# Gated branch for the first four pairs held in PSUM and joined to the residual row mix by accumulation

A Trainium2 kernel in raw Bass, reviewed for correctness before it was run.

## The reference

~~~python
import numpy as np
import jax
import jax.numpy as jnp
def _softmax(x, axis=-1):
    return jax.nn.softmax(x, axis=axis)
def _gelu(x):
    return jax.nn.gelu(x, approximate=True)
def _silu(x):
    return jax.nn.silu(x)
def _sigmoid(x):
    return jax.nn.sigmoid(x)
def _layernorm(x, axis=-1, eps=1e-05):
    m = jnp.mean(x, axis=axis, keepdims=True)
    v = jnp.var(x, axis=axis, keepdims=True)
    return (x - m) / jnp.sqrt(v + eps)
def _scatter_add(tgt, idx, src, axis=0):
    return tgt.at[idx].add(src)
def _segment_sum(src, seg, n):
    return jax.ops.segment_sum(src, seg, n)
kernel_name = 'mk_flamingo_gated_d1_seqx_r8_5a0d71'
def setup_inputs(seed: int=0):
    np.random.seed(seed)
    _w = jnp.asarray
    def _rec_inputs():
        import jax
        import jax.numpy as jnp
        _rk = jax.random.key(seed)
        x = 7.22e-05 + 1 * jax.random.normal(jax.random.fold_in(_rk, 1), (32, 64, 512), jnp.float32)
        _lenS = 64 - jax.random.randint(jax.random.fold_in(_rk, 7), (32,), 0, max(1, 64 // 4) + 1, jnp.int32)
        _lenS2 = 64 - jax.random.randint(jax.random.fold_in(_rk, 8), (32,), 0, max(1, 64 // 4) + 1, jnp.int32)
        _ctx_4096P = jax.random.normal(jax.random.fold_in(_rk, 11), (32, 16, 512), jnp.float32)
        _ctx_4096c = jax.random.dirichlet(jax.random.fold_in(_rk, 511), 0.3 * jnp.ones((16,), jnp.float32), (32, 64))
        _ctx_4096t = jnp.einsum('bsk,bkd->bsd', _ctx_4096c, _ctx_4096P)
        _ctx_4096t = _ctx_4096t * jax.lax.rsqrt(jnp.mean(jnp.square(_ctx_4096t)) + 1e-12) * 0.953939
        ctx_4096 = 4.13588e-05 + 0.999923 * (_ctx_4096t + 0.3 * jax.random.normal(jax.random.fold_in(_rk, 611), (32, 64, 512), jnp.float32))
        _g = jax.random.normal(jax.random.fold_in(_rk, 9001), (2, 1), jnp.float32)
        _g = jnp.sign(_g) * jnp.maximum(jnp.abs(_g), 1.0) + (_g == 0) * 1.0
        g_xattn = _g[0]
        g_ffn = _g[1]
        return (x, ctx_4096, g_xattn, g_ffn)
    x, ctx_4096, g_xattn, g_ffn = _rec_inputs()
    def _L0_xattn_setup():
        import jax, jax.numpy as jnp
        import numpy as np
        HEADS = 8
        WINDOW = 16
        def _pointwise(W, b, t):
            return jnp.einsum('oc,bct->bot', W, t) + b[None, :, None]
        key = jax.random.key(seed)
        ks = jax.random.split(key, 10)
        B, C, T = (4, 64, 512)
        s = 0.02
        return {'x': jax.random.normal(ks[0], (B, C, T), jnp.float32), 'cond': jax.random.normal(ks[1], (B, C, T), jnp.float32), 'Wq': jax.random.normal(ks[2], (C, C), jnp.float32) * s, 'bq': jnp.zeros((C,), jnp.float32), 'Wk': jax.random.normal(ks[3], (C, C), jnp.float32) * s, 'bk': jnp.zeros((C,), jnp.float32), 'Wv': jax.random.normal(ks[4], (C, C), jnp.float32) * s, 'bv': jnp.zeros((C,), jnp.float32), 'Wo': jax.random.normal(ks[5], (C, C), jnp.float32) * s, 'bo': jnp.zeros((C,), jnp.float32)}
    _L0_xattn_all = _L0_xattn_setup()
    _L0_xattn_in = {k: v for k, v in _L0_xattn_all.items() if k in ('Wq', 'bq', 'Wk', 'bk', 'Wv', 'bv', 'Wo', 'bo')}
    del _L0_xattn_all
    def _L0_ffn_setup():
        import jax, jax.numpy as jnp
        import numpy as np
        N_STREAMS = 4
        DIM = 128
        SINKHORN_ITERS = 50
        SINKHORN_TAU = 0.1
        RMS_EPS = 1.1920929e-07
        def sinkhorn_log(logits, num_iters=SINKHORN_ITERS, tau=SINKHORN_TAU):
            Z = logits / tau
            u0 = jnp.zeros(Z.shape[:-1], Z.dtype)
            v0 = jnp.zeros_like(u0)
            def step(carry, _):
                u, v = carry
                u = -jax.nn.logsumexp(Z + v[..., None, :], axis=-1)
                v = -jax.nn.logsumexp(Z + u[..., :, None], axis=-2)
                return ((u, v), None)
            (u, v), _ = jax.lax.scan(step, (u0, v0), None, length=num_iters)
            return jnp.exp(Z + u[..., :, None] + v[..., None, :])
        key = jax.random.key(seed)
        ks = jax.random.split(key, 6)
        B, T = (4, 256)
        n, C = (N_STREAMS, DIM)
        wd = n * C
        x = jax.random.normal(ks[0], (B, T, wd), dtype=jnp.float32)
        W_res = 0.01 * jax.random.normal(ks[1], (n * n, wd), dtype=jnp.float32)
        W_pre = 0.01 * jax.random.normal(ks[2], (n, wd), dtype=jnp.float32)
        W_post = 0.01 * jax.random.normal(ks[3], (n, wd), dtype=jnp.float32)
        H_res_base = jnp.full((n, n), -0.5, dtype=jnp.float32)
        H_res_base = H_res_base.at[jnp.arange(n), jnp.arange(n)].set(0.0)
        H_pre_base = jnp.zeros((n,), dtype=jnp.float32).at[0].set(1.0)
        H_post_base = jnp.zeros((n,), dtype=jnp.float32)
        gate = jnp.array([5.0], dtype=jnp.float32)
        W_branch = 1.0 / np.sqrt(C) * jax.random.normal(ks[4], (C, C), dtype=jnp.float32)
        return {'x': x, 'W_res': W_res, 'W_pre': W_pre, 'W_post': W_post, 'H_res_base': H_res_base, 'H_pre_base': H_pre_base, 'H_post_base': H_post_base, 'gate': gate, 'W_branch': W_branch}
    _L0_ffn_all = _L0_ffn_setup()
    _L0_ffn_in = {k: v for k, v in _L0_ffn_all.items() if k in ('W_res', 'W_pre', 'W_post', 'H_res_base', 'H_pre_base', 'H_post_base', 'gate', 'W_branch')}
    del _L0_ffn_all
    return {'x': x, 'ctx_4096': ctx_4096, 'g_xattn': g_xattn, 'g_ffn': g_ffn, 'L0_xattn_Wq': _L0_xattn_in['Wq'], 'L0_xattn_bq': _L0_xattn_in['bq'], 'L0_xattn_Wk': _L0_xattn_in['Wk'], 'L0_xattn_bk': _L0_xattn_in['bk'], 'L0_xattn_Wv': _L0_xattn_in['Wv'], 'L0_xattn_bv': _L0_xattn_in['bv'], 'L0_xattn_Wo': _L0_xattn_in['Wo'], 'L0_xattn_bo': _L0_xattn_in['bo'], 'L0_ffn_W_res': _L0_ffn_in['W_res'], 'L0_ffn_W_pre': _L0_ffn_in['W_pre'], 'L0_ffn_W_post': _L0_ffn_in['W_post'], 'L0_ffn_H_res_base': _L0_ffn_in['H_res_base'], 'L0_ffn_H_pre_base': _L0_ffn_in['H_pre_base'], 'L0_ffn_H_post_base': _L0_ffn_in['H_post_base'], 'L0_ffn_gate': _L0_ffn_in['gate'], 'L0_ffn_W_branch': _L0_ffn_in['W_branch']}
def reference(x, ctx_4096, g_xattn, g_ffn, L0_xattn_Wq, L0_xattn_bq, L0_xattn_Wk, L0_xattn_bk, L0_xattn_Wv, L0_xattn_bv, L0_xattn_Wo, L0_xattn_bo, L0_ffn_W_res, L0_ffn_W_pre, L0_ffn_W_post, L0_ffn_H_res_base, L0_ffn_H_pre_base, L0_ffn_H_post_base, L0_ffn_gate, L0_ffn_W_branch):
    import jax
    import jax.numpy as jnp
    def _L0_xattn_ref(x, cond, Wq, bq, Wk, bk, Wv, bv, Wo, bo):
        import jax, jax.numpy as jnp
        import numpy as np
        HEADS = 8
        WINDOW = 16
        def _pointwise(W, b, t):
            return jnp.einsum('oc,bct->bot', W, t) + b[None, :, None]
        B, C, T = x.shape
        H, W = (HEADS, WINDOW)
        hd = C // H
        scale = hd ** (-0.5)
        pad_left = W // 2
        pad_right = W - pad_left - 1
        q = _pointwise(Wq, bq, x)
        k = _pointwise(Wk, bk, cond)
        v = _pointwise(Wv, bv, cond)
        k = jnp.pad(k, ((0, 0), (0, 0), (pad_left, pad_right)))
        v = jnp.pad(v, ((0, 0), (0, 0), (pad_left, pad_right)))
        idx = jnp.arange(T)[:, None] + jnp.arange(W)[None, :]
        k_win = k[:, :, idx].reshape(B, H, hd, T, W)
        v_win = v[:, :, idx].reshape(B, H, hd, T, W)
        qh = q.reshape(B, H, hd, T)
        dots = jnp.einsum('bhdt,bhdtw->bhtw', qh, k_win) * scale
        attn = jax.nn.softmax(dots, axis=-1)
        out = jnp.einsum('bhtw,bhdtw->bhdt', attn, v_win)
        out = out.reshape(B, C, T)
        return _pointwise(Wo, bo, out)
    def _L0_ffn_ref(x, W_res, W_pre, W_post, H_res_base, H_pre_base, H_post_base, gate, W_branch):
        import jax, jax.numpy as jnp
        import numpy as np
        N_STREAMS = 4
        DIM = 128
        SINKHORN_ITERS = 50
        SINKHORN_TAU = 0.1
        RMS_EPS = 1.1920929e-07
        def sinkhorn_log(logits, num_iters=SINKHORN_ITERS, tau=SINKHORN_TAU):
            Z = logits / tau
            u0 = jnp.zeros(Z.shape[:-1], Z.dtype)
            v0 = jnp.zeros_like(u0)
            def step(carry, _):
                u, v = carry
                u = -jax.nn.logsumexp(Z + v[..., None, :], axis=-1)
                v = -jax.nn.logsumexp(Z + u[..., :, None], axis=-2)
                return ((u, v), None)
            (u, v), _ = jax.lax.scan(step, (u0, v0), None, length=num_iters)
            return jnp.exp(Z + u[..., :, None] + v[..., None, :])
        B, T, nC = x.shape
        n = N_STREAMS
        C = nC // n
        x_norm = x * jax.lax.rsqrt(jnp.mean(x * x, axis=-1, keepdims=True) + RMS_EPS)
        H_res_logits = (x_norm @ W_res.T).reshape(B, T, n, n) + H_res_base
        H_pre_logits = x_norm @ W_pre.T + H_pre_base
        H_post_logits = x_norm @ W_post.T + H_post_base
        H_res = sinkhorn_log(H_res_logits)
        H_pre = jax.nn.softmax(H_pre_logits, axis=-1)
        H_post = jax.nn.softmax(H_post_logits, axis=-1)
        g = jax.nn.sigmoid(gate)[0]
        I = jnp.eye(n, dtype=H_res.dtype)
        H_res = (1.0 - g) * I + g * H_res
        x_streams = x.reshape(B, T, n, C)
        x_pre = jnp.einsum('btnc,btn->btc', x_streams, H_pre)
        y = x_pre @ W_branch
        x_mixed = jnp.einsum('btij,btjc->btic', H_res, x_streams)
        y_distributed = jnp.einsum('btc,btn->btnc', y, H_post)
        return (x_mixed + y_distributed).reshape(B, T, nC)
    x = x + jnp.tanh(g_xattn[0]) * _L0_xattn_ref(_layernorm(x, axis=-1), ctx_4096, L0_xattn_Wq, L0_xattn_bq, L0_xattn_Wk, L0_xattn_bk, L0_xattn_Wv, L0_xattn_bv, L0_xattn_Wo, L0_xattn_bo)
    x = x + jnp.tanh(g_ffn[0]) * _L0_ffn_ref(_layernorm(x, axis=-1), L0_ffn_W_res, L0_ffn_W_pre, L0_ffn_W_post, L0_ffn_H_res_base, L0_ffn_H_pre_base, L0_ffn_H_post_base, L0_ffn_gate, L0_ffn_W_branch)
    return x
_drawn_inputs = setup_inputs
def setup_inputs(seed=0):
    import zlib
    import numpy as np
    out = dict(_drawn_inputs(seed))
    spreads = {'L0_xattn_bq': (0.0, 0.8),
     'L0_xattn_bk': (0.0, 2.0),
     'L0_xattn_bv': (0.0, 0.642),
     'L0_xattn_bo': (0.0, 0.1),
     'L0_ffn_H_post_base': (0.0, 0.335)}
    factors = {'ctx_4096': 8.0, 'L0_xattn_Wq': 8.0, 'L0_xattn_Wk': 8.0, 'L0_xattn_Wv': 8.0}
    for name, (base, spread) in spreads.items():
        noise = np.random.default_rng([zlib.crc32(name.encode()), seed]).standard_normal(out[name].shape)
        drawn = base * np.exp(spread * noise) if base else spread * noise
        out[name] = jnp.asarray(drawn.astype(out[name].dtype))
    for name, factor in factors.items():
        out[name] = (out[name] * factor).astype(out[name].dtype)
    return out
~~~

## The kernel before

This version passed the check below.

Parts that the change does not touch are left out, as marked.

~~~python
from contextlib import ExitStack
import numpy as np
import concourse.bass as bass
from concourse import mybir
F32 = mybir.dt.float32
BF16 = mybir.dt.bfloat16
ALU = mybir.AluOpType
ACT = mybir.ActivationFunctionType
AX = mybir.AxisListType
P = 128
B, C, T = 32, 64, 512
HEADS, WINDOW = 8, 16
HD = C // HEADS
SCALE = float(HD) ** -0.5
PAD = WINDOW // 2
U, V = 4, 4
TB = 32
NTB = T // TB
KW = 48
NBLK = NTB + 1
TP = NBLK * TB
VW = TB + 1
PAIRS = B // 2
GT = 4
NG = NTB // GT
GROUPS = PAIRS * NG
NS, DIM = 4, 128
NTOK = B * C
TILES = NTOK * NS // P
QT = P // TB
NLOG = NS * NS + 2 * NS
NG1 = NS + 1
ITERS = 50
TAU = 0.1
LN_EPS = 1e-5
RMS_EPS = 1.1920929e-07
NEG = -1e30
LIFT = 2.0 ** 100
LN_LIFT = 100 * float(np.log(2.0))
C_BQ, C_BK, C_BV, C_BO, C_GX, C_GF, C_GATE, C_BASE = 0, 1, 2, 3, 4, 5, 6, 7
NSMALL = C_BASE + NLOG
K_ID, K_MASK, K_TOK, K_HEAD = 0, P, P + KW, 2 * P + KW
NCONST = K_HEAD + V
NPICK = NS * P + 2 * (NS - 1)
HALVES = 2 * (ITERS - 1)
STREAMS = 3
UNROLL = 7
assert (ITERS - 1) % UNROLL == 0
class Step:
    def __init__(self, i, c, per=2):
        self.i, self.c, self.per, self.fixed = i, c, per, isinstance(i, int)
    def at(self, off):
        return Step(self.i, self.c + off, self.per)
    def exists(self):
        return not self.fixed or 0 <= self.p < PAIRS
    @property
    def p(self):
        return self.i * self.per + self.c
    @property
    def b(self):
        return self.c % 2
    @property
    def uses(self):
        return self.i * (self.per // 2) + (self.c // 2 + 1)
class Group:
    def __init__(self, step, g):
        self.step, self.g = step.at(g // NG), g % NG
    def at(self, off):
# ... lines 69 to 77 left out
def build(nc, x, ctxin, small, consts, pick_rows, w4, wl, wb, out, xn_dram):
    with ExitStack() as ctx:
        def sb(name, shape, dt=F32):
            return ctx.enter_context(nc.sbuf_tensor(name, shape, dt))
        def pb(name, shape):
            return ctx.enter_context(nc.psum_tensor(name, shape, F32))
        def sem(name):
            return ctx.enter_context(nc.semaphore(name))
# ... lines 86 to 91 left out
        wl_sb = sb("wl_sb", [P, NS, NLOG])
        wb_sb = sb("wb_sb", [P, DIM])
        ident = consts_sb[:, K_ID:K_ID + P]
        head_mask = consts_sb[:, K_HEAD:K_HEAD + V]
# ... lines 96 to 133 left out
        NZERO = 13
# ... lines 135 to 147 left out
        xt_mm, xt_ev, l_mm, l_ev, z_mm, z_ev = (sem(s) for s in ("xt_mm", "xt_ev", "l_mm", "l_ev", "z_mm", "z_ev"))
        def settle(eng):
            eng.sem_inc(settled, 1)
        def run_pairs(eng, program, after_first=lambda: None):
            program(Step(-1, 0))
            after_first()
# ... lines 154 to 160 left out
            for i in (PAIRS // 2 - 1, PAIRS // 2):
                for c in range(2):
                    program(Step(i, c))
            program(Step(PAIRS // 2 + 1, 0))
        def row(t, s):
            return t[:, bass.ds(s.p, 1), :].rearrange("p a n -> p (a n)")
        x_pair = x.rearrange("(q b) c t -> q (b c) t", b=2)
        ctx_pair = ctxin.rearrange("(q b) c t -> q (b c) t", b=2)
        xn_pair = xn_dram.rearrange("(q r) n -> q r n", r=P)
        xn_tile = xn_dram.rearrange("(q t r) (j n) -> q (r j) t n", t=QT, r=TB, j=NS)
        def pick(ap, s):
            return ap[bass.ds(s.p, 1)].rearrange("a r n -> (a r) n")
        def pick_tile(ap, s):
            return ap[bass.ds(s.p, 1)].rearrange("a r t n -> (a r) t n")
        hbd = [sb(f"hbd{b}", [P, QT, TB, NS]) for b in range(2)]
        gbd = [sb(f"gbd{b}", [P, QT, TB, NS]) for b in range(2)]
        h_tok = sb("h_tok", [P, PAIRS, NS, NS])
        g_tok = sb("g_tok", [P, PAIRS, NS, NG1])
        h_row = sb("h_row", [P, QT, PAIRS, NS])
        g_row = sb("g_row", [P, QT, PAIRS, NG1])
        tok = sb("tok", [P, 8, PAIRS])
        gates = sb("gates", [P, PAIRS, 2, NS])
# ... lines 183 to 189 left out
        pick_ld, g_mv, g_row_rdy, h_mv, h_row_rdy = (sem(s) for s in ("pick_ld", "g_mv", "g_row_rdy", "h_mv", "h_row_rdy"))
        red, lnd, rec, mul = ([sem(f"{s}{k}") for k in range(STREAMS)] for s in ("red", "lnd", "rec", "mul"))
        xr_all_ld, out_st = sem("xr_all_ld"), sem("out_st")
        g_rdy, gz_mm, gz_ev, y_rdy = sem("g_rdy"), sem("gz_mm"), sem("gz_ev"), sem("y_rdy")
        h_rdy, hx_mm, out_rdy = sem2("h_rdy"), sem("hx_mm"), sem("out_rdy")
        cuts = [PAIRS * k // STREAMS for k in range(STREAMS + 1)]
        streams = [slice(cuts[k], cuts[k + 1]) for k in range(STREAMS)]
        whole = slice(0, PAIRS)
        def over_j(t, g):
            return t[:, g].unsqueeze(3).broadcast_to([P, g.stop - g.start, NS, NS])
        def over_i(t, g):
            return t[:, g].unsqueeze(2).broadcast_to([P, g.stop - g.start, NS, NS])
        def cols(t, g):
            return t[:, g].rearrange("p a i j -> p a j i")
        def flat(t):
            return t[:].rearrange("p a b -> p (a b)") if len(t.shape) == 3 else t[:].rearrange("p a b c -> p (a b c)")
        out_rows = out.rearrange("b c n -> (b c) n").rearrange("(q t r) (j n) -> q (r j) t n", t=QT, r=TB, j=NS)
        m_ps = [s_ps[0][:, 0, :], s_ps[1][:, 0, :], s_ps[0][:, 1, :], s_ps[1][:, 1, :]]
        h_bd = hbd + gbd
        tok_mask = consts_sb[:, K_TOK:K_TOK + P].rearrange("p (t i) -> p t i", i=NS).unsqueeze(1)\
            .broadcast_to([P, QT, TB, NS])
        def run_mix(eng, program, per=2):
            for c in range(per):
                program(Step(0, c, per))
            with eng.Fori(1, PAIRS // per) as i:
                for c in range(per):
                    program(Step(i, c, per))
        def of_pair(t, s, cols):
            return t[:, :, bass.ds(s.p, 1), cols].rearrange("p t a k -> p t (a k)")
        def own_token(t, s):
            return of_pair(t, s, slice(0, NS)).unsqueeze(2).broadcast_to([P, QT, TB, NS])
        def tiles(t):
            return t.rearrange("p (t n) -> p t n", t=QT)
        def refine_and_apply(eng, s, mv, ln, step, src, dst, done):
            var, y, t = mv[:, 1:2], ln[:, 1:2], ln[:, 2:3]
            settle(eng)
            eng.tensor_scalar(t, var, LN_EPS, y, ALU.add, ALU.mult).then_inc(step, 1)
            eng.wait_ge(step, s.p * 3 + 1)
            settle(eng)
            eng.tensor_scalar(ln[:, 3:4], t, y, -0.5, ALU.mult, ALU.mult).then_inc(step, 1)
            eng.wait_ge(step, s.p * 3 + 2)
            settle(eng)
            eng.tensor_scalar(t, ln[:, 3:4], 1.5, y, ALU.add, ALU.mult).then_inc(step, 1)
            eng.wait_ge(step, s.p * 3 + 3)
            settle(eng)
            eng.tensor_scalar(dst, src, mv[:, 0:1], t, ALU.subtract, ALU.mult).then_inc(done, 1)
        def normalise_input(eng, s2):
            eng.wait_ge(y1, s2.p + 1)
            if s2.at(-2).exists():
                eng.wait_ge(q_mm, s2.p - 1)
            refine_and_apply(eng, s2, mv1[s2.b], ln1[s2.b], nw1, x_in[s2.b][:], xn[s2.b][:], xn_rdy)
        with nc.Block() as block:
            @block.sync
            def _(sp):
                def load_x(s):
                    sp.dma_start(x_in[s.b][:], pick(x_pair, s)).then_inc(x_ld[s.b], 16)
                def load_ctx(s):
                    sp.dma_start(ctx_in[s.b][:], pick(ctx_pair, s)).then_inc(c_ld[s.b], 16)
                load_x(Step(0, 0))
                sp.dma_start(small_sb[:], small).then_inc(small_ld, 16)
                sp.dma_start(w4_sb[:], w4).then_inc(w_ld, 16)
                load_ctx(Step(0, 0))
                sp.dma_start(consts_sb[:], consts).then_inc(const_ld, 16)
                load_x(Step(0, 1))
                load_ctx(Step(0, 1))
                sp.dma_start(wl_sb[:], wl).then_inc(wf_ld, 16)
                sp.dma_start(wb_sb[:], wb).then_inc(wf_ld, 16)
# ... lines 257 to 291 left out
                def store(s):
                    sp.wait_ge(out_rdy, s.p + 1)
                    settle(sp)
                    sp.dma_start(pick_tile(out_rows, s), tiles(row(z_all, s))).then_inc(out_st, 16)
                run_mix(sp, store)
                sp.wait_ge(out_st, 16 * PAIRS)
            @block.tensor
            def _(pe):
                pe.wait_ge(w_ld, 16)
                def scores(n):
# ... lines 302 to 311 left out
                    for h in range(2):
# ... lines 313 to 315 left out
                        for e in range(2):
                            tb = n.g * GT + 2 * h + e
                            t0 = tb * TB
                            mm = pe.matmul(s_ps[n.b][:, h, e * V * KW:(e + 1) * V * KW],
                                           q_bd[s.b][:, tb].rearrange("p u t -> p (u t)"),
                                           k_bd[s.b][:, :, t0:t0 + KW], start=False, stop=(e == 1), skip_group_check=True)
                    mm.then_inc(sc, 1)
                def values(n):
                    s = n.step
# ... lines 325 to 329 left out
                    for e in range(GT):
                        for k in range(2):
                            mm = pe.matmul(o_ps[:, e, 0:U * VW], prob_t[n.b][:, k, e, :],
                                           v_bd[s.b][:, :, n.g * GT + e + k, :], start=(k == 0), stop=(k == 1))
                    mm.then_inc(pv, 1)
                def rows_transposed(m, s1):
                    pe.wait_ge(xn2_rdy, m.p + 1)
# ... lines 337 to 340 left out
                    for j in range(NS):
                        mm = pe.transpose(a_ps[:, j * P:(j + 1) * P], xn2[m.b][:, j * P:(j + 1) * P], ident)
                    mm.then_inc(xt_mm, 1)
                def logits(m, outputs):
                    if m.fixed and m.p == 0:
# ... lines 346 to 348 left out
                    for j in range(NS):
                        mm = pe.matmul(l_ps, xr_t[m.b][:, j:QT * P:NS], wl_sb[:, j, :],
                                       start=(j == 0), stop=(j == NS - 1))
                    mm.then_inc(l_mm, 1)
                def branch(m, s1):
                    if s1.exists():
                        pe.wait_ge(q_ev, s1.p + 1)
                    for t in range(QT):
                        mm = pe.matmul(a_ps[:, t * DIM:(t + 1) * DIM], xr_t[m.b][:, t * P:(t + 1) * P], wb_sb[:],
                                       start=True, stop=True)
                    mm.then_inc(z_mm, 1)
                def pair(s):
                    s1, m1, m2, m3 = s.at(1), s.at(-1), s.at(-2), s.at(-3)
                    for g in range(NG):
# ... lines 363 to 370 left out
                        if g == 1 and m3.exists() and draining:
                            logits(m3, GROUPS)
                        if g == 3 and m2.exists() and not draining:
                            rows_transposed(m2, s1)
                        if g == 3 and m1.exists():
                            pe.wait_ge(oc, m1.p + 1)
                            if s1.exists():
                                pe.wait_ge(k_ev, s1.p + 1)
                            pe.matmul(b_ps[:], w4_sb[:, 3, :], o_c[m1.b][:], start=True, stop=True).then_inc(wo, 1)
                        if g == 3 and m2.exists() and draining:
                            rows_transposed(m2, s1)
                        if g == 0 and s1.exists():
# ... lines 383 to 385 left out
                            elif s.exists():
                                pe.wait_ge(v_ev, s.p + 1)
                            pe.matmul(a_ps[:], w4_sb[:, 0, :], xn[s1.b][:], start=True, stop=True).then_inc(q_mm, 1)
                        if g == 1 and s1.exists():
                            pe.wait_ge(c_ld[s1.b], s1.uses * 16)
                            if m2.exists():
                                pe.wait_ge(x2_rdy, m2.p + 1)
                            elif s.exists():
                                pe.wait_ge(k_ev, s.p + 1)
                            pe.matmul(b_ps[:], w4_sb[:, 1, :], ctx_in[s1.b][:], start=True, stop=True).then_inc(k_mm, 1)
                        if g == 1 and m3.exists():
                            branch(m3, s1)
                        if g == 2 and s1.exists():
                            if m3.exists():
                                pe.wait_ge(z_ev, m3.p + 1)
                            else:
                                pe.wait_ge(q_ev, s1.p + 1)
                            pe.matmul(a_ps[:], w4_sb[:, 2, :], ctx_in[s1.b][:], start=True, stop=True).then_inc(v_mm, 1)
                run_pairs(pe, pair)
                pe.wait_ge(sub, GROUPS)
                pe.wait_ge(z_ev, PAIRS)
                pe.wait_ge(l_ev, PAIRS)
                def to_rows(src, n, dst, done):
                    for t in range(QT):
                        for j in range(NS):
                            c0 = t * P + NS - 1 - j
                            mm = pe.matmul(dst[:, t * PAIRS * n:(t + 1) * PAIRS * n].rearrange("p (a k) -> p a k", k=n),
                                           pick_sb[:, c0:c0 + P], src[:, :, j, :], start=(j == 0), stop=(j == NS - 1))
                    mm.then_inc(done, 1)
                def branch_mixed(s):
                    pe.wait_ge(g_rdy, s.p + 1)
                    if s.at(-2).exists():
                        pe.wait_ge(gz_ev, s.p - 1)
                    for t in range(QT):
                        mm = pe.matmul(m_ps[s.b][:, t * DIM:(t + 1) * DIM], gbd[s.b][:, t].rearrange("p a i -> p (a i)"),
                                       row(z_all, s)[:, t * DIM:(t + 1) * DIM], start=True, stop=True)
                    mm.then_inc(gz_mm, 1)
                def rows_mixed(s):
                    pe.wait_ge(h_rdy[s.b], s.uses)
                    if s.at(-4).exists():
                        pe.wait_ge(out_rdy, s.p - 3)
                    for t in range(QT):
                        mm = pe.matmul(m_ps[s.c % 4][:, t * DIM:(t + 1) * DIM],
                                       h_bd[s.c % 4][:, t].rearrange("p a i -> p (a i)"),
                                       row(xr_all, s)[:, t * DIM:(t + 1) * DIM], start=True, stop=True)
                    mm.then_inc(hx_mm, 1)
                pe.wait_ge(pick_ld, 16)
                pe.wait_ge(vec_b, VB["g"])
                to_rows(g_tok, NG1, a_ps, g_mv)
                run_mix(pe, branch_mixed)
                pe.wait_ge(vec_b, VB["h"])
                to_rows(h_tok, NS, b_ps, h_mv)
                pe.wait_ge(gz_ev, PAIRS)
                pe.wait_ge(xr_all_ld, 16 * 4)
                run_mix(pe, rows_mixed, 4)
            @block.vector
            def _(v):
                for t in k_bd:
                    v.memset(t[:, :, 0:PAD], 0.0).then_inc(zeroed, 1)
                    v.memset(t[:, :, PAD + T:TP], 0.0).then_inc(zeroed, 1)
                for t in v_sb:
                    v.memset(t[:, 0:PAD], 0.0).then_inc(zeroed, 1)
                    v.memset(t[:, PAD + T:TP], 0.0).then_inc(zeroed, 1)
                for t in v_t:
                    v.memset(t[:, :, TB:VW], 1.0).then_inc(zeroed, 1)
                for t in prob:
                    v.memset(t[:, :, KW:2 * TB], 0.0).then_inc(zeroed, 1)
                def clear():
                    v.wait_ge(const_ld, 16)
                    v.tensor_copy(ident_bf[:], ident).then_inc(const_rdy, 1)
                    v.tensor_copy(mask_bf[:], consts_sb[:, K_MASK:K_MASK + KW]).then_inc(const_rdy, 1)
                    v.wait_ge(act_g, 3)
                    v.tensor_scalar(gains[:, 6:7], gains[:, 2:3], 1.0, None, ALU.add).then_inc(vec_g, 1)
                    v.wait_ge(vec_g, 1)
                    v.reciprocal(gains[:, 7:8], gains[:, 6:7]).then_inc(vec_g, 1)
                    v.wait_ge(vec_g, 2)
                    v.tensor_tensor(gains[:, 4:5], gains[:, 7:8], gains[:, 1:2], ALU.mult).then_inc(vec_g, 1)
                    v.wait_ge(vec_g, 3)
                    v.tensor_tensor(gains[:, 5:6], gains[:, 1:2], gains[:, 4:5], ALU.subtract).then_inc(gain_rdy, 1)
                    v.wait_ge(small_ld, 16)
                    v.tensor_tensor(gains[:, 3:4], gains[:, 0:1], small_sb[:, C_BO:C_BO + 1],
                                    ALU.mult).then_inc(gain_rdy, 1)
                    v.tensor_tensor(bk_head[:], head_mask, small_sb[:, C_BK:C_BK + 1].broadcast_to([P, V]),
                                    ALU.mult).then_inc(gain_rdy, 1)
                    v.wait_ge(gain_rdy, 3)
                    v.wait_ge(zeroed, NZERO)
                    for t in (v_bd[0], q_bd[1], v_bd[1]):
                        v.memset(t[:], 0.0).then_inc(cleared, 1)
                def pair(s):
                    s2, s1, m1, m2, m3 = s.at(2), s.at(1), s.at(-1), s.at(-2), s.at(-3)
                    for g in range(NG):
                        n = Group(s, g)
                        if g == 3 and s2.fixed and s2.p == 0:
                            normalise_input(v, s2)
                        if g == 2 and s.fixed and s.p == PAIRS + 1:
                            deviations()
                        if g == 3 and m1.exists():
# ... lines 483 to 486 left out
                        if n.exists():
                            scores = s_ps[n.b][:, :, 0:2 * V * KW].rearrange("p h (a k) -> p h a k", k=KW)
                            v.wait_ge(sc, n.n + 1)
                            v.tensor_reduce(negmax[n.b][:].rearrange("p (h a) -> p h a", h=2), scores,
                                            AX.X, ALU.max, negate=True).then_inc(mx, 1)
                            v.wait_ge(mx, n.n + 1)
                            if n.at(-2).exists():
                                v.wait_ge(tr, n.n - 1)
                            v.tensor_tensor(prob[n.b][:, :, 0:KW].rearrange("p (h a) k -> p h a k", h=2), scores,
                                            negmax[n.b][:].rearrange("p (h a) -> p h a", h=2).unsqueeze(3)
                                            .broadcast_to([P, 2, 2 * V, KW]), ALU.add).then_inc(sub, 1)
                        if n.at(-3).exists():
                            m = n.at(-3)
# ... lines 500 to 532 left out
                        if g == 0 and m2.exists():
# ... lines 534 to 537 left out
                            v.scalar_tensor_tensor(x2[m2.b][:], b_ps[:], gains[:, 0:1], x_res[m2.b][:],
                                                   ALU.mult, ALU.add).then_inc(x2_rdy, 1)
                            v.wait_ge(x2_rdy, m2.p + 1)
                            if m3.exists():
# ... lines 542 to 546 left out
                            v.wait_ge(st2, m2.p + 1)
                            v.tensor_copy(row(mv_all, m2), mv2[m2.b][:]).then_inc(mvc, 1)
                n = [0]
                def link(ins, name=None):
# ... lines 551 to 553 left out
                    assert name is None or VB[name] == n[0], (name, n[0])
                def newton(arg, dst):
                    y, t, w = tok[:, 1, :], tok[:, 0, :], tok[:, 2, :]
                    link(v.tensor_tensor(t, arg, y, ALU.mult))
# ... lines 558 to 598 left out
                link(v.tensor_reduce(sums[:], cols(e4, whole), AX.X, ALU.add), "col_sum")
                link(v.tensor_tensor(gates[:], gates[:], gates_m[:, 1].unsqueeze(3).broadcast_to(gate_shape), ALU.mult))
                link(v.tensor_scalar(gates[:, :, 1, :], gates[:, :, 1, :], gains[:, 1:2], None, ALU.mult))
                v.wait_ge(act_b, 9)
                link(v.tensor_tensor(m4[:], m4[:], over_i(lns, whole), ALU.subtract), "col_ln")
                shape = [P, PAIRS, NS, NS]
                link(v.tensor_tensor(g_tok[:, :, :, 0:NS], gates[:, :, 0, :].unsqueeze(3).broadcast_to(shape),
                                     gates[:, :, 1, :].unsqueeze(2).broadcast_to(shape), ALU.mult))
                link(v.tensor_copy(g_tok[:, :, :, NS], mean.unsqueeze(2).broadcast_to([P, PAIRS, NS])), "g")
                v.wait_ge(act_b, 10)
                def sum_rows(k):
                    v.tensor_reduce(sums[:, streams[k]], m4[:, streams[k]], AX.X, ALU.add).then_inc(red[k], 1)
                def sum_cols(k):
                    v.tensor_reduce(sums[:, streams[k]], cols(m4, streams[k]), AX.X, ALU.add).then_inc(red[k], 1)
                def scale(k, n, over):
                    g = streams[k]
                    v.wait_ge(rec[k], n + 1)
                    v.tensor_tensor(m4[:, g], m4[:, g], over(recs, g), ALU.mult).then_inc(mul[k], 1)
                for k in range(STREAMS):
                    sum_rows(k)
                with v.Fori(0, (ITERS - 1) // UNROLL) as i:
                    for it in range(UNROLL):
                        for half, over, sum_other in ((0, over_j, sum_cols), (1, over_i, sum_rows)):
                            n = i * (2 * UNROLL) + (it * 2 + half)
                            scale(0, n, over)
                            scale(1, n, over)
                            v.wait_ge(mul[0], n + 1)
                            sum_other(0)
                            v.wait_ge(mul[1], n + 1)
                            sum_other(1)
                            scale(2, n, over)
                            v.wait_ge(mul[2], n + 1)
                            sum_other(2)
                v.wait_ge(mul[STREAMS - 1], HALVES)
                done = [VB["g"]]
                def last(ins):
                    done[0] += 1
                    ins.then_inc(vec_b, 1)
                    v.wait_ge(vec_b, done[0])
                last(v.tensor_scalar(h_tok[:], cols(m4, whole), 1.0 / LIFT, gains[:, 4:5], ALU.mult, ALU.mult))
                dg = h_tok[:].rearrange("p a j k -> p a (j k)")[:, :, 0:NS * NS:NS + 1]
                last(v.tensor_tensor(dg, dg, diag.unsqueeze(2).broadcast_to([P, PAIRS, NS]), ALU.add))
                assert done[0] == VB["h"]
                v.wait_ge(h_row_rdy, 1)
                v.wait_ge(gz_mm, PAIRS)
                def rows_out(s):
                    v.wait_ge(hx_mm, s.p + 1)
                    v.wait_ge(y_rdy, s.p + 1)
                    v.tensor_tensor(row(z_all, s), m_ps[s.c % 4], row(z_all, s), ALU.add).then_inc(out_rdy, 1)
                def mix_pair(s):
                    if s.b == 0:
                        if s.at(-4).exists():
                            v.wait_ge(hx_mm, s.p - 3)
                        v.tensor_tensor(h_bd[s.c % 4][:], tok_mask, own_token(h_row, s), ALU.mult).then_inc(h_rdy[0], 1)
                    if s.at(-3).exists():
                        rows_out(s.at(-3))
                run_mix(v, mix_pair, 4)
                for c in range(1, 4):
                    rows_out(Step(PAIRS // 4 - 1, c, 4))
            @block.scalar
            def _(a):
                a.wait_ge(small_ld, 16)
                a.activation(gains[:, 0:1], small_sb[:, C_GX:C_GX + 1], ACT.Tanh).then_inc(act_g, 1)
                a.activation(gains[:, 1:2], small_sb[:, C_GF:C_GF + 1], ACT.Tanh).then_inc(act_g, 1)
                a.preload_act_table_set("natural_log_exp_and_others")
                a.activation(gains[:, 2:3], small_sb[:, C_GATE:C_GATE + 1], ACT.Exp, scale=-1.0).then_inc(act_g, 1)
                def pair(s):
                    s2, s1, m2, m3 = s.at(2), s.at(1), s.at(-2), s.at(-3)
                    for g in range(NG):
                        n = Group(s, g)
                        if g == 1 and s1.exists():
                            a.wait_ge(q_mm, s1.p + 1)
                            if s1.fixed and s1.p < 2:
                                a.wait_ge(cleared if s1.p else zeroed, 3 if s1.p else NZERO)
                            if s1.at(-2).exists():
                                a.wait_ge(sc, s1.at(-1).p * NG)
                            for u in range(U):
                                r = slice(TB * u, TB * u + TB)
                                ins = a.activation(q_bd[s1.b][r, :, u, :],
                                                   a_ps[r, :].rearrange("p (a t) -> p a t", t=TB),
                                                   ACT.Identity, bias=small_sb[r, C_BQ:C_BQ + 1])
                            ins.then_inc(q_ev, 1)
                        if g == 2 and m3.exists():
                            a.wait_ge(z_mm, m3.p + 1)
                            a.copy(row(z_all, m3), a_ps[:]).then_inc(z_ev, 1)
                        if g == 2 and s1.exists():
                            a.wait_ge(k_mm, s1.p + 1)
                            if s1.fixed and s1.p == 0:
                                a.wait_ge(gain_rdy, 3)
                                a.wait_ge(const_ld, 16)
# ... lines 689 to 721 left out
                        if g == 1 and m3.exists() and not draining:
                            a.wait_ge(l_mm, m3.p + 1)
                            a.wait_ge(pv, n.n - 1)
                            a.copy(row(logit, m3), l_ps).then_inc(l_ev, 1)
                        if n.at(-2).exists():
                            m = n.at(-2)
# ... lines 728 to 740 left out
                        if g == 1 and m3.exists() and draining:
                            a.wait_ge(l_mm, m3.p + 1)
                            a.copy(row(logit, m3), l_ps).then_inc(l_ev, 1)
                        if g == 0 and m2.exists():
                            a.wait_ge(st2, m2.p + 1)
# ... lines 746 to 770 left out
                answer(a.activation(lns[:], sums[:], ACT.Ln))
                after("col_ln")
                answer(a.activation(m4[:], m4[:], ACT.Exp, bias=LN_LIFT))
                def logs(k, n):
                    g = streams[k]
                    a.wait_ge(red[k], n + 1)
                    a.activation(lns[:, g], sums[:, g], ACT.Ln, scale=1.0 / LIFT).then_inc(lnd[k], 1)
                def reciprocals(k, n):
                    g = streams[k]
                    a.wait_ge(lnd[k], n + 1)
                    a.activation(recs[:, g], lns[:, g], ACT.Exp, scale=-1.0).then_inc(rec[k], 1)
                def iteration(it):
                    for half in range(2):
                        n = it * 2 + half
                        logs(0, n)
                        logs(1, n)
                        reciprocals(0, n)
                        reciprocals(1, n)
                        logs(2, n)
                        reciprocals(2, n)
                def copy_branch(s):
                    a.wait_ge(gz_mm, s.p + 1)
                    a.copy(row(z_all, s), m_ps[s.b]).then_inc(gz_ev, 1)
                def seven(i, copies=False):
                    for it in range(UNROLL):
                        iteration(i * UNROLL + it)
                        if copies and it % 2 == 0:
                            copy_branch(Step(i, it // 2 - 8, 4))
                seven(0)
                a.wait_ge(g_mv, 1)
                a.copy(flat(g_row), a_ps[:, 0:QT * PAIRS * NG1]).then_inc(g_row_rdy, 1)
                seven(1)
                with a.Fori(2, 2 + PAIRS // 4) as i:
                    seven(i, copies=True)
                for i in range(2 + PAIRS // 4, (ITERS - 1) // UNROLL):
                    seven(i)
                a.wait_ge(h_mv, 1)
                a.copy(flat(h_row), b_ps[:, 0:QT * PAIRS * NS]).then_inc(h_row_rdy, 1)
            @block.gpsimd
            def _(pool):
                pool.memset(q_bd[0][:], 0.0).then_inc(zeroed, 1)
                def pair(s):
                    s2, m1 = s.at(2), s.at(-1)
                    for g in range(NG):
                        n = Group(s, g)
                        if g == 3 and s2.exists() and not (s2.fixed and s2.p == 0):
                            normalise_input(pool, s2)
                        if n.at(-3).exists():
                            m = n.at(-3)
                            pool.wait_ge(ov, m.n + 1)
                            pool.wait_ge(rd, m.n + 1)
                            o = o_t[m.step.b][:, m.g * GT * U:(m.g + 1) * GT * U, :]
                            pool.tensor_tensor(o, o, rden[m.b][:].rearrange("p e u -> p (e u)").unsqueeze(2)
                                               .broadcast_to([P, GT * U, HD]), ALU.mult).then_inc(nrm, 1)
                        if g == 0 and m1.exists():
                            if m1.fixed and m1.p == 0:
                                pool.wait_ge(gain_rdy, 3)
                            pool.wait_ge(r_ld[m1.b], m1.uses * 16)
                            settle(pool)
                            pool.tensor_scalar(x_res[m1.b][:], x_res[m1.b][:], gains[:, 3:4], None,
                                               ALU.add).then_inc(xres, 1)
                run_pairs(pool, pair)
                def branch_coefficients(s):
                    if s.at(-2).exists():
                        pool.wait_ge(gz_mm, s.p - 1)
                    pool.tensor_tensor(gbd[s.b][:], tok_mask, own_token(g_row, s), ALU.mult).then_inc(g_rdy, 1)
                    if s.at(-2).exists():
                        add_mean(s.at(-2))
                def add_mean(s):
                    pool.wait_ge(gz_ev, s.p + 1)
                    y = tiles(row(z_all, s))
                    pool.tensor_tensor(y, y, of_pair(g_row, s, slice(NS, NG1)).broadcast_to([P, QT, DIM]),
                                       ALU.add).then_inc(y_rdy, 1)
                pool.wait_ge(g_row_rdy, 1)
                run_mix(pool, branch_coefficients)
                for c in range(2):
                    add_mean(Step(PAIRS // 2 - 1, c))
                pool.wait_ge(h_row_rdy, 1)
                pool.wait_ge(gz_mm, PAIRS)
                def row_coefficients(s):
                    if s.b == 1:
                        if s.at(-4).exists():
                            pool.wait_ge(hx_mm, s.p - 3)
                        pool.tensor_tensor(h_bd[s.c % 4][:], tok_mask, own_token(h_row, s), ALU.mult)\
                            .then_inc(h_rdy[1], 1)
                run_mix(pool, row_coefficients, 4)
VB = {"w": 10, "z_sub": 18, "gates_sub": 20, "row_sum": 21, "col_sub": 24, "col_sum": 27, "col_ln": 30, "g": 32, "h": 34}
def kernel(**inputs):
    import concourse.bacc as bacc
    from concourse.bass_utils import run_bass_kernel_spmd
    a = {k: np.asarray(val) for k, val in inputs.items()}
    f32 = np.float32
    small = np.zeros((P, NSMALL), f32)
    for col, name in ((C_BQ, "bq"), (C_BK, "bk"), (C_BV, "bv"), (C_BO, "bo")):
        for b in range(2):
            small[b * C:(b + 1) * C, col] = a["L0_xattn_" + name]
    small[:, C_GX], small[:, C_GF], small[:, C_GATE] = a["g_xattn"][0], a["g_ffn"][0], a["L0_ffn_gate"][0]
    small[:, C_BASE:C_BASE + NS * NS] = a["L0_ffn_H_res_base"].reshape(1, -1)
    small[:, C_BASE + NS * NS:C_BASE + NS * NS + NS] = a["L0_ffn_H_pre_base"][None]
# ... lines 870 to 879 left out
    for b in range(2):
        r = slice(b * C, (b + 1) * C)
        for k, name in enumerate(("Wq", "Wk", "Wv")):
            w4[r, k, r] = a["L0_xattn_" + name].T
# ... lines 884 to 886 left out
    wl = np.concatenate([a["L0_ffn_W_res"], a["L0_ffn_W_pre"], a["L0_ffn_W_post"]])
    wl = np.ascontiguousarray(wl.reshape(NLOG, NS, DIM).transpose(2, 1, 0))
    pick_rows = np.zeros((P, NPICK), f32)
    pick_rows[np.arange(P), NS * np.arange(P) + NS - 1] = 1.0
    arrays = {"x": a["x"], "ctx": a["ctx_4096"], "small": small, "consts": consts, "pick": pick_rows, "w4": w4, "wl": wl,
              "wb": a["L0_ffn_W_branch"]}
    nc = bacc.Bacc("TRN2", target_bir_lowering=False, num_devices=1)
    aps = [nc.dram_tensor(k, val.shape, F32, kind="ExternalInput").ap() for k, val in arrays.items()]
    out = nc.dram_tensor("out", (B, C, T), F32, kind="ExternalOutput").ap()
    xn_dram = nc.dram_tensor("xn_scratch", (NTOK, T), F32, kind="Internal").ap()
# ... lines 897 to 900 left out
~~~

## The change

The change saves a round trip through SBUF for the first `KEPT = 4` of the sixteen pairs. Pairs 4 to 15 still run the branch product, the ScalarE copy and the GpSimd mean addition during the Sinkhorn iterations. Late in those iterations the products of pairs 0 to 3 are left in the four `m_ps` banks. `rows_mixed` then adds the residual mix to them with `start=False`, and `rows_out` adds the per-token mean as it evacuates, so the final phase can start with fewer copies and additions outstanding.

~~~diff
--- before.py
+++ after.py
@@ -43,8 +43,10 @@
 NCONST = K_HEAD + V
 NPICK = NS * P + 2 * (NS - 1)
 HALVES = 2 * (ITERS - 1)
 STREAMS = 3
+LATE = 8
+KEPT = 4
 UNROLL = 7
 assert (ITERS - 1) % UNROLL == 0
 class Step:
     def __init__(self, i, c, per=2):
@@ -207,14 +209,21 @@
         m_ps = [s_ps[0][:, 0, :], s_ps[1][:, 0, :], s_ps[0][:, 1, :], s_ps[1][:, 1, :]]
         h_bd = hbd + gbd
         tok_mask = consts_sb[:, K_TOK:K_TOK + P].rearrange("p (t i) -> p t i", i=NS).unsqueeze(1)\
             .broadcast_to([P, QT, TB, NS])
-        def run_mix(eng, program, per=2):
-            for c in range(per):
-                program(Step(0, c, per))
-            with eng.Fori(1, PAIRS // per) as i:
+        def run_mix(eng, program, per=2, peeled=1):
+            for i in range(peeled):
                 for c in range(per):
                     program(Step(i, c, per))
+            with eng.Fori(peeled, PAIRS // per) as i:
+                for c in range(per):
+                    program(Step(i, c, per))
+        def run_branch(eng, program):
+            for c in range(2):
+                program(Step(KEPT // 2, c))
+            with eng.Fori(KEPT // 2 + 1, PAIRS // 2) as i:
+                for c in range(2):
+                    program(Step(i, c))
         def of_pair(t, s, cols):
             return t[:, :, bass.ds(s.p, 1), cols].rearrange("p t a k -> p t (a k)")
         def own_token(t, s):
             return of_pair(t, s, slice(0, NS)).unsqueeze(2).broadcast_to([P, QT, TB, NS])
@@ -412,31 +421,39 @@
                             mm = pe.matmul(dst[:, t * PAIRS * n:(t + 1) * PAIRS * n].rearrange("p (a k) -> p a k", k=n),
                                            pick_sb[:, c0:c0 + P], src[:, :, j, :], start=(j == 0), stop=(j == NS - 1))
                     mm.then_inc(done, 1)
                 def branch_mixed(s):
-                    pe.wait_ge(g_rdy, s.p + 1)
-                    if s.at(-2).exists():
-                        pe.wait_ge(gz_ev, s.p - 1)
+                    pe.wait_ge(g_rdy, s.p - (KEPT - 1))
+                    if not (s.fixed and s.p < KEPT + 2):
+                        pe.wait_ge(gz_ev, s.p - (KEPT + 1))
+                    branch_products(m_ps[s.b], gbd[s.b], s, True)
+                def branch_products(dst, coefficients, s, stop):
                     for t in range(QT):
-                        mm = pe.matmul(m_ps[s.b][:, t * DIM:(t + 1) * DIM], gbd[s.b][:, t].rearrange("p a i -> p (a i)"),
-                                       row(z_all, s)[:, t * DIM:(t + 1) * DIM], start=True, stop=True)
+                        mm = pe.matmul(dst[:, t * DIM:(t + 1) * DIM], coefficients[:, t].rearrange("p a i -> p (a i)"),
+                                       row(z_all, s)[:, t * DIM:(t + 1) * DIM], start=True, stop=stop,
+                                       skip_group_check=True)
                     mm.then_inc(gz_mm, 1)
                 def rows_mixed(s):
                     pe.wait_ge(h_rdy[s.b], s.uses)
                     if s.at(-4).exists():
                         pe.wait_ge(out_rdy, s.p - 3)
                     for t in range(QT):
                         mm = pe.matmul(m_ps[s.c % 4][:, t * DIM:(t + 1) * DIM],
                                        h_bd[s.c % 4][:, t].rearrange("p a i -> p (a i)"),
-                                       row(xr_all, s)[:, t * DIM:(t + 1) * DIM], start=True, stop=True)
+                                       row(xr_all, s)[:, t * DIM:(t + 1) * DIM], start=not (s.fixed and s.p < KEPT),
+                                       stop=True, skip_group_check=True)
                     mm.then_inc(hx_mm, 1)
                 pe.wait_ge(pick_ld, 16)
                 pe.wait_ge(vec_b, VB["g"])
                 to_rows(g_tok, NG1, a_ps, g_mv)
-                run_mix(pe, branch_mixed)
+                run_branch(pe, branch_mixed)
+                pe.wait_ge(gz_ev, PAIRS - KEPT)
+                pe.wait_ge(mul[STREAMS - 1], HALVES - LATE)
+                for c in range(KEPT):
+                    pe.wait_ge(g_rdy, PAIRS - KEPT + c + 1)
+                    branch_products(m_ps[c], h_bd[c], Step(0, c, KEPT), False)
                 pe.wait_ge(vec_b, VB["h"])
                 to_rows(h_tok, NS, b_ps, h_mv)
-                pe.wait_ge(gz_ev, PAIRS)
                 pe.wait_ge(xr_all_ld, 16 * 4)
                 run_mix(pe, rows_mixed, 4)
             @block.vector
             def _(v):
@@ -642,18 +659,22 @@
                 v.wait_ge(h_row_rdy, 1)
                 v.wait_ge(gz_mm, PAIRS)
                 def rows_out(s):
                     v.wait_ge(hx_mm, s.p + 1)
-                    v.wait_ge(y_rdy, s.p + 1)
-                    v.tensor_tensor(row(z_all, s), m_ps[s.c % 4], row(z_all, s), ALU.add).then_inc(out_rdy, 1)
+                    if s.fixed and s.p < KEPT:
+                        v.tensor_tensor(tiles(row(z_all, s)), tiles(m_ps[s.c % 4]), of_pair(g_row, s, slice(NS, NG1))
+                                        .broadcast_to([P, QT, DIM]), ALU.add).then_inc(out_rdy, 1)
+                    else:
+                        v.wait_ge(y_rdy, s.p - (KEPT - 1))
+                        v.tensor_tensor(row(z_all, s), m_ps[s.c % 4], row(z_all, s), ALU.add).then_inc(out_rdy, 1)
                 def mix_pair(s):
                     if s.b == 0:
                         if s.at(-4).exists():
                             v.wait_ge(hx_mm, s.p - 3)
                         v.tensor_tensor(h_bd[s.c % 4][:], tok_mask, own_token(h_row, s), ALU.mult).then_inc(h_rdy[0], 1)
                     if s.at(-3).exists():
                         rows_out(s.at(-3))
-                run_mix(v, mix_pair, 4)
+                run_mix(v, mix_pair, 4, 2)
                 for c in range(1, 4):
                     rows_out(Step(PAIRS // 4 - 1, c, 4))
             @block.scalar
             def _(a):
@@ -788,22 +809,22 @@
                         reciprocals(1, n)
                         logs(2, n)
                         reciprocals(2, n)
                 def copy_branch(s):
-                    a.wait_ge(gz_mm, s.p + 1)
+                    a.wait_ge(gz_mm, s.p - (KEPT - 1))
                     a.copy(row(z_all, s), m_ps[s.b]).then_inc(gz_ev, 1)
                 def seven(i, copies=False):
                     for it in range(UNROLL):
                         iteration(i * UNROLL + it)
                         if copies and it % 2 == 0:
-                            copy_branch(Step(i, it // 2 - 8, 4))
+                            copy_branch(Step(i, it // 2 + KEPT - 8, 4))
                 seven(0)
                 a.wait_ge(g_mv, 1)
                 a.copy(flat(g_row), a_ps[:, 0:QT * PAIRS * NG1]).then_inc(g_row_rdy, 1)
                 seven(1)
-                with a.Fori(2, 2 + PAIRS // 4) as i:
+                with a.Fori(2, 2 + (PAIRS - KEPT) // 4) as i:
                     seven(i, copies=True)
-                for i in range(2 + PAIRS // 4, (ITERS - 1) // UNROLL):
+                for i in range(2 + (PAIRS - KEPT) // 4, (ITERS - 1) // UNROLL):
                     seven(i)
                 a.wait_ge(h_mv, 1)
                 a.copy(flat(h_row), b_ps[:, 0:QT * PAIRS * NS]).then_inc(h_row_rdy, 1)
             @block.gpsimd
@@ -829,23 +850,29 @@
                             settle(pool)
                             pool.tensor_scalar(x_res[m1.b][:], x_res[m1.b][:], gains[:, 3:4], None,
                                                ALU.add).then_inc(xres, 1)
                 run_pairs(pool, pair)
+                def spread_branch(dst, s):
+                    pool.tensor_tensor(dst[:], tok_mask, own_token(g_row, s), ALU.mult).then_inc(g_rdy, 1)
                 def branch_coefficients(s):
-                    if s.at(-2).exists():
-                        pool.wait_ge(gz_mm, s.p - 1)
-                    pool.tensor_tensor(gbd[s.b][:], tok_mask, own_token(g_row, s), ALU.mult).then_inc(g_rdy, 1)
-                    if s.at(-2).exists():
+                    if s.fixed and s.p < KEPT + 2:
+                        spread_branch(gbd[s.b], s)
+                    else:
+                        pool.wait_ge(gz_mm, s.p - (KEPT + 1))
+                        spread_branch(gbd[s.b], s)
                         add_mean(s.at(-2))
                 def add_mean(s):
-                    pool.wait_ge(gz_ev, s.p + 1)
+                    pool.wait_ge(gz_ev, s.p - (KEPT - 1))
                     y = tiles(row(z_all, s))
                     pool.tensor_tensor(y, y, of_pair(g_row, s, slice(NS, NG1)).broadcast_to([P, QT, DIM]),
                                        ALU.add).then_inc(y_rdy, 1)
                 pool.wait_ge(g_row_rdy, 1)
-                run_mix(pool, branch_coefficients)
+                run_branch(pool, branch_coefficients)
                 for c in range(2):
                     add_mean(Step(PAIRS // 2 - 1, c))
+                pool.wait_ge(gz_mm, PAIRS - KEPT)
+                for c in range(KEPT):
+                    spread_branch(h_bd[c], Step(0, c, KEPT))
                 pool.wait_ge(h_row_rdy, 1)
                 pool.wait_ge(gz_mm, PAIRS)
                 def row_coefficients(s):
                     if s.b == 1:
~~~

## The check

The check is the build for the chip, then a run in the instruction-level simulator with its race detector on. The run must end, and the outputs must be finite and agree with the reference within bounds. The ways it can end:

A. it passes
B. a data race: two accesses to the same memory (SBUF, PSUM or DRAM) that nothing orders, a PSUM bank conflict among them
C. a semaphore race: a wait that different increments can meet, or an increment or clear that is not ordered with a wait and can change what the wait sees
D. deadlock or hang: instructions wait on each other for ever, whether the build finds the cycle, the simulator stops, or the run times out
E. NaN or inf turns up in an output or on the way
F. wrong values: finite, but they differ from the reference by more than the check allows
G. a read of memory that was never written or still holds another tile's data, or an access out of bounds
H. the build refuses the kernel: no space, an operand or instruction that the hardware rules do not allow, or a check of the builder such as low-precision accumulation
I. the chip stops the program with an error

## The review, before the run

**PSUM accumulation in `m_ps` (least trust).** Each `m_ps[k]` is one `s_ps[b][:, h, :]` slice. It receives QT*DIM = 512 fp32 columns, which is exactly one 2 KiB bank. The kept call is `branch_products(m_ps[c], h_bd[c], Step(0, c, KEPT), False)`. Its body issues four matmuls, each into 128 columns of that bank and all 128 partitions, and every one has `start=True`.

The Trainium skill's page on PSUM says a starting matmul clears the written bits, not the data, over the whole bank in every quadrant it writes. The trace for one kept bank is:

- t=0 sets the bits of columns 0–127.
- t=1 clears the bank's bits and sets 128–255.
- t=2 clears again and sets 256–383.
- t=3 clears again and sets 384–511.

All four products are present as data, but only columns 384–511 still carry set bits.

`rows_mixed` for p < 4 then runs with `start=not (s.fixed and s.p < KEPT)`, which is False. At t=0, 1 and 2 it finds clear bits and overwrites, so the branch product is lost. Only t=3 accumulates.

Until now repeated starts in a bank were harmless, because each group finished before the next start and nothing was added later. `skip_group_check=True` silences the group check that concerns this overlap. A start only at t=0 would be correct: later columns would find clear bits, overwrite and set them.

**Size of the error.** The lost term is tanh(g_ffn)·H_post·(x_pre @ W_branch).
- `H_pre` is near (0.475, 0.175, 0.175, 0.175), so x_pre has rms about 0.56.
- `W_branch` has about unit gain, H_post is about 0.25 and tanh is at least 0.76.
- The loss is therefore about 0.1 rms, with peaks several times that, against outputs of order 1 to 2.
- It affects 3 of 4 tiles in 4 of 16 pairs, or 3/16 of the output. All of it is finite.

**Counts checked and found safe.**
- `gz_mm`: 12 from `run_branch` (p = 4..15) plus 4 kept gives 16. VectorE and GpSimd wait for `PAIRS`.
- `gz_ev`: `Step(i, it // 2 + KEPT - 8, 4)` for i = 2..4 gives p = 4..15, so 12. PE waits for `PAIRS - KEPT`.
- `g_rdy`: 12 + 4. The kept waits are 13 to 16.
- `y_rdy`: 12. `rows_out` at p = 4 waits for 1 and at p = 15 for 12.
- ScalarE still runs 2 + 3 + 2 = 7 calls of `seven`.
- VectorE peels two trips, so `rows_out` for p = 0..4 is fixed. The loop starts at p = 5 and the tail covers 13..15.

**Buffer reuse.**
- `h_bd[2]` and `h_bd[3]` are `gbd`. GpSimd waits `gz_mm` ≥ 12 before rewriting them.
- Row coefficients replace all four only after `gz_mm` ≥ 16, when the kept products have read them.
- Banks 0 and 1 are free after `gz_ev` ≥ 12. Banks 2 and 3 are free after `sub` ≥ GROUPS.
- `z_all` rows 0–3 are read by PE before `gz_mm` 16 and written by VectorE afterwards.

**`g_row` read on VectorE.** There is no direct `g_row_rdy` wait. It is ordered through GpSimd's `g_row_rdy` wait, `g_rdy`, PE and `gz_mm`.

**Deadlock.** PE waits for `mul[2]` ≥ 90 of 98. By then all 12 branch products are issued and copied, so ScalarE and VectorE need nothing further from PE inside the loop.

**Shapes.** The mean operand is [P, QT, 1] broadcast to [P, QT, DIM], the same form GpSimd already uses. The instruction has only one PSUM input.

Remaining doubt: whether the simulator clears bits over the whole bank or only over the written columns.

A 13%, B 3%, C 1%, D 2%, E 1%, F 77%, G 1%, H 2%, I 0%

Forecast: F

## The result

The version gave wrong values.

~~~text
output 0 (32, 64, 512): relative error 6.544e-02 (under 2e-2 is asked for); farthest at (7, 29, 157): -1.346813440322876 for -2.2369885444641113
~~~

## The repair

A later version passed the same check. Against the failing version:

~~~diff
--- before.py
+++ after.py
@@ -38,19 +38,19 @@
 LIFT = 2.0 ** 100
 LN_LIFT = 100 * float(np.log(2.0))
 C_BQ, C_BK, C_BV, C_BO, C_GX, C_GF, C_GATE, C_BASE = 0, 1, 2, 3, 4, 5, 6, 7
 NSMALL = C_BASE + NLOG
 K_ID, K_MASK, K_TOK, K_HEAD = 0, P, P + KW, 2 * P + KW
 NCONST = K_HEAD + V
 NPICK = NS * P + 2 * (NS - 1)
 HALVES = 2 * (ITERS - 1)
 STREAMS = 3
-LATE = 8
+LATE = 5
 KEPT = 4
 UNROLL = 7
 assert (ITERS - 1) % UNROLL == 0
 class Step:
     def __init__(self, i, c, per=2):
         self.i, self.c, self.per, self.fixed = i, c, per, isinstance(i, int)
     def at(self, off):
         return Step(self.i, self.c + off, self.per)
     def exists(self):
@@ -423,19 +423,19 @@
                     mm.then_inc(done, 1)
                 def branch_mixed(s):
                     pe.wait_ge(g_rdy, s.p - (KEPT - 1))
                     if not (s.fixed and s.p < KEPT + 2):
                         pe.wait_ge(gz_ev, s.p - (KEPT + 1))
                     branch_products(m_ps[s.b], gbd[s.b], s, True)
                 def branch_products(dst, coefficients, s, stop):
                     for t in range(QT):
                         mm = pe.matmul(dst[:, t * DIM:(t + 1) * DIM], coefficients[:, t].rearrange("p a i -> p (a i)"),
-                                       row(z_all, s)[:, t * DIM:(t + 1) * DIM], start=True, stop=stop,
+                                       row(z_all, s)[:, t * DIM:(t + 1) * DIM], start=stop or t == 0, stop=stop,
                                        skip_group_check=True)
                     mm.then_inc(gz_mm, 1)
                 def rows_mixed(s):
                     pe.wait_ge(h_rdy[s.b], s.uses)
                     if s.at(-4).exists():
                         pe.wait_ge(out_rdy, s.p - 3)
                     for t in range(QT):
                         mm = pe.matmul(m_ps[s.c % 4][:, t * DIM:(t + 1) * DIM],
                                        h_bd[s.c % 4][:, t].rearrange("p a i -> p (a i)"),
~~~

## Which parts matter

Each of these was run through the same check:

- only the part of the repair at lines 47 to 47 (from `LATE = 8`) of the failing version: gave wrong values, as before
- only the part of the repair at lines 432 to 432 (from `row(z_all, s)[:, t * DIM:(t + 1) * DIM], start=True, stop=stop,`) of the failing version: passed the check

## Why

**The fault.** The kept pairs store their branch products with `branch_products(m_ps[c], h_bd[c], Step(0, c, KEPT), False)`. That body issues four matmuls, one per tile t, into four 128-column quarters of one 512-column fp32 PSUM bank. Every one of them carries `start=True, stop=stop`.

The Trainium skill's page on PSUM states that a starting matmul clears the written bits of the whole 2 KiB bank in each quadrant it writes, and leaves the data alone. All four matmuls write all 128 partitions. So each start wipes the bits that the earlier quarters had set. After t=3 the bank holds four correct products, but only columns 384–511 have set bits.

Later `rows_mixed` runs for p < 4 with `start=not (s.fixed and s.p < KEPT)`, which is False. At t=0, 1 and 2 the bits are clear, so the residual product overwrites the branch product. Only at t=3 does it add. `rows_out` then adds the mean and the result is stored, finite but without the branch term at t=0, 1 and 2.

**The tool's point.** The farthest element is (7, 29, 157).

- Batch 7 is the second half of pair 3, so its row within the pair is 64 + 29 = 93.
- `out_rows` splits rows as `(q t r)` with r = 32, so row 93 is t = 2, r = 29.
- Column 157 is stream j = 1, n = 29.

Pair 3 is a kept pair and t = 2 is one of the lost quarters. The output there is off by about 0.89. The affected part is 3 of 4 tiles in 4 of 16 pairs, or 3/16 of the output.

**The repair.** The line that cures it is `start=stop or t == 0, stop=stop,`. For the kept calls `stop` is False, so only t=0 starts. It clears the bank once. The matmuls at t=1, 2 and 3 find clear bits, overwrite whatever the bank held and set their own bits. At the end all 512 columns are set, and all four matmuls of `rows_mixed` accumulate. For pairs 4 to 15 `stop` is True, so every matmul still starts. Nothing accumulates onto those results, so they were right before and remain right.

The part runs decide: this line alone passed. It changes the arithmetic and is a cure; nothing in the check was relaxed.

`LATE = 5` has nothing to do with it. It only moves PE's wait from `mul[STREAMS - 1]` ≥ 90 to ≥ 93 of 98 increments, so the kept products cannot be issued before that later count. Alone it gave wrong values as before.

**Not settled.** The figure 6.544e-02 is not derived here: the exact form of the error measure and the sign of `g_ffn` are not shown. Only the farthest element is printed, so the confinement to pairs 0–3 and t = 0..2 is read from the code, not from a map of errors.

## On a chip

Yes, a trn2 chip would give the same kind of wrong output without any error. This rests on the Trainium skill's page on PSUM, which reports as measured that a start clears the bits of the whole bank in the quadrants written, and that a later matmul without a start then overwrites silently.

## The review in hindsight

The review was right. The deciding step was the list from t=0 to t=3 that tracked the bits apart from the data: "All four products are present as data, but only columns 384–511 still carry set bits." It also named the start only at t=0 as the correct form, which is what the repair does. Its remaining doubt, whether the simulator clears the whole bank or only the written columns, is closed by the run in which that one line passed.

There is a flaw in the size estimate. A loss of "about 0.1 rms" over 3/16 of the output is about 0.043 rms overall. Against "outputs of order 1 to 2" that is a ratio of roughly 0.02 to 0.04, from just above the 2e-2 bound to about twice it if the check compares rms values, which is not shown; the review never did this division. It also took the output size without asking for the sign of tanh(g_ffn), since a negative gate would make the residual mix partly cancel x. The forecast of F over A therefore rested on a margin that was not worked out, and the measured 6.544e-02 was larger than that ratio.

## What to carry to other kernels

When a change turns finished PSUM results into seeds for a later matmul with `start=False`, track the written bits of the bank separately from its data. Several starts in one bank are harmless while nothing accumulates afterwards; once something does, check that the first matmul in that bank and quadrant starts and that no later one there starts before the accumulation is done, since a later start clears the bits of every column of the bank in the quadrants it writes. A flag such as `skip_group_check=True` on such matmuls is a reason to do that trace by hand, because the loss is finite and raises no error.
